# A change to a kernel

A Trainium2 kernel in Tile. Each change is traced through the code before it is run; then its result is given, and at the end why.

## The inputs

From the reference program:

~~~python
kernel_name = 'mk_conv_preact_d2_conv_nchw48_42d280'
~~~

The reference program's inputs, by name, type and shape:

~~~text
x: float32 [1, 48, 256, 256]
L0_conv_w_qkv: float32 [144, 48]
L0_conv_w_dw: float32 [144, 1, 3, 3]
L0_conv_temperature: float32 [8, 1, 1]
L0_conv_w_proj: float32 [48, 48]
L1_conv_Ws: float32 [3, 64, 64]
L1_conv_Hs: float32 [3, 64, 64]
L1_conv_Cs: float32 [3, 48, 48]
~~~

## The kernel

This version passes the check below. Parts that the changes do not touch are left out, as marked.

~~~python
import math
from contextlib import ExitStack
import concourse.bass as bass
import concourse.tile as tile
from concourse import mybir
from concourse._compat import with_exitstack
from concourse.masks import make_identity
F32 = mybir.dt.float32
F32R = mybir.dt.float32r
AF = mybir.ActivationFunctionType
ALU = mybir.AluOpType
AX = mybir.AxisListType
PSUM = bass.MemoryType.PSUM
DRAM = bass.MemoryType.DRAM
C = 48
H = W = 256
HALF = H // 2
P2 = 2 * C
SP3 = 4
PF = 128
KS = 4
KK = KS * KS
NH = 8
HD = C * KK // NH
NT = (H // KS) * (W // KS)
NBORDER = (H // KS + 2) * (W // KS + 2) - NT
EPS = 1e-5
TMAX = 60.0
CH = 7
CR = 9
HC = 3 * C // NH
NP1 = CH * HC
NZ = NP1 // 3
PX = W // KS
H0 = 2
M0 = (H0 - 1) * HC
M1 = (NH - H0) * HC
GROUPS = [(1, H0), (H0, NH)]
NOT = 2
SR = 4
TP = 256
T3 = 3
WS = 64
HE = HC // 3
SP1 = 3
BR = 16
BQ = 4
QR = HALF // 2
BI = (BR + 2) * HE
BN = 4 * PX
# ... lines 51 to 66 left out
):
# ... lines 68 to 70 left out
    const = ctx.enter_context(tc.tile_pool(name="const", bufs=1))
    dram = ctx.enter_context(tc.tile_pool(name="dram", bufs=1, space=DRAM))
    TR = 2 * CR * KS + (CH - 1) * CR * KS
    CN = CR * PX
    t1 = [dram.tile([(h1 - h0) * HC, TR, W + 2], F32, name=f"t1_{h0}") for h0, h1 in GROUPS]
    qkv = [None] + [dram.tile([3, 3, CH, HD, CN + PX], F32, name=f"qkv{h}") for h in range(1, NH)]
    t0 = dram.tile([HC, H + 2, W], F32, name="t0")
    qkv0 = dram.tile([3, 3, 4, HD, BQ, BN], F32, name="qkv0")
    os_ = dram.tile([NT // TP, C * KK, TP], F32, name="os_")
    x1s = dram.tile([C, H, W], F32, name="x1s")
    ident = const.tile([128, 128], F32, name="ident")
    make_identity(nc, ident)
    plain = const.tile([128, 2], F32, name="plain")
    nc.vector.memset(plain[:, 0:1], 0.0)
    nc.vector.memset(plain[:, 1:2], 1.0)
    border = const.tile([128, 1], F32, name="border")
    nc.vector.memset(border, math.log(NBORDER))
    ones = const.tile([1, 1], F32, name="ones")
    nc.vector.memset(ones, 1.0)
    tb = const.tile([1, NH], F32, name="tb")
    nc.gpsimd.dma_start(out=tb, in_=temp.rearrange("h a b -> (a b) h"))
    rows_of = [[slice(s * 64 + k, (s + 1) * 64, SP3) for k in range(3)] for s in range(2)]
    plain = const.tile([128, 2], F32, name="plain")
    nc.vector.memset(plain[:, 0:1], 0.0)
    nc.vector.memset(plain[:, 1:2], 1.0)
    gm = const.tile([PF, PF], F32, name="gm")
    wq = const.tile([PF, 64], F32, name="wq")
    nc.vector.memset(wq, 0.0)
    wr = const.tile([64 + C, M1], F32, name="wr")
    wp = const.tile([P2, PF], F32, name="wp")
    spread = const.tile([C, PF], F32, name="spread")
    same = const.tile([NP1, NP1], F32, name="same")
    nmul = const.tile([NP1, NH], F32, name="nmul")
    nadd = const.tile([NP1, 1], F32, name="nadd")
    nmul3 = const.tile([NP1, NH], F32, name="nmul3")
    taps = ExitStack()
    early_only = taps.enter_context(tc.tile_pool(name="diag", bufs=1, side="right"))
    fold = early_only.tile([PF, 64 + C], F32, name="fold")
    band = early_only.tile([BI, 3, 3, HD], F32, name="band")
    same4 = early_only.tile([HD, HD], F32, name="same4")
    temp0 = early_only.tile([HD, 1], F32, name="temp0")
    dws = w_dw.rearrange("(z h e) i a b -> z e h (i a b)", z=3, h=NH)
    with tc.tile_pool(name="ini", bufs=1, side="right") as ini, tc.tile_pool(name="ips", bufs=2, space=PSUM) as ips:
        one_half = ini.tile([C, 2, PF], F32, name="half")
        nc.vector.memset(one_half, 0.0)
        twice = ini.tile([C, 64 + C], F32, name="twice")
        nc.vector.memset(twice, 0.0)
        w48 = ini.tile([C, 3 * C], F32, name="w48")
        nc.gpsimd.dma_start(out=w48, in_=w_qkvT)
        g48 = ini.tile([C, C], F32, name="g48")
        nc.gpsimd.dma_start(out=g48, in_=gmat[0:C, 0:C])
        p48 = ini.tile([C, C], F32, name="p48")
# ... lines 123 to 130 left out
        def through(lhsT, rhs, more=()):
            ps = ips.tile([128, 512], F32, name="ips")
            ps = ps[: lhsT.shape[1], : rhs.shape[1]]
            pairs = [(lhsT, rhs), *more]
            for i, (a, b) in enumerate(pairs):
                nc.tensor.matmul(ps, lhsT=a, rhs=b, start=(i == 0), stop=(i + 1 == len(pairs)))
            return ps
        def by_head(w, h0, h1):
            return w.rearrange("p (z h e) -> p z h e", z=3, h=NH)[:, :, h0:h1]
        def mixed(w, n):
            return w[:, : n * HC].rearrange("p (h z e) -> p z h e", h=n, z=3)
        ps = through(spread, w48)
        for h in range(H0):
            to = wq[:, : HC * SP1].rearrange("p (z e u) -> p z e u", z=3, u=SP1)[:, :, :, h]
            nc.vector.tensor_copy(to, by_head(ps, h, h + 1).rearrange("p z h e -> p z (h e)"))
        ps = through(twice, w48)
        nc.vector.tensor_copy(mixed(wr, NH - H0), by_head(ps, H0, NH))
        nc.vector.tensor_copy(fold, through(one_half[:, 0], twice))
        gs = ini.tile([C, PF], F32, name="gs")
        nc.vector.tensor_copy(gs, through(g48, spread))
        nc.vector.tensor_copy(gm, through(spread, gs))
        wt = ini.tile([C, 2, P2], F32, name="wt")
        nc.vector.memset(wt, 0.0)
        ps = ips.tile([128, 512], F32, name="ips")
# ... lines 155 to 158 left out
        w27 = ini.tile([HE, 3, 9], F32, name="w27")
        for z in range(3):
            nc.gpsimd.dma_start(out=w27[:, z, :], in_=dws[z][:, 0, :])
        pick6 = ini.tile([HE, BR + 2, HE], F32, name="pick6")
# ... lines 163 to 165 left out
        dwk = ini.tile([BI, 3, 3, 3], F32, name="dwk")
# ... lines 167 to 170 left out
        moved = ini.tile([BI, 3, HD], F32, name="moved")
# ... lines 172 to 185 left out
        pick4 = ini.tile([4, 4, HD // 4], F32, name="pick4")
# ... lines 187 to 191 left out
        tabs = const.tile([1, 2], F32, name="tabs")
        nc.vector.tensor_reduce(tabs[:, 0:1], tb, AX.X, ALU.max)
        nc.vector.tensor_reduce(tabs[:, 1:2], tb, AX.X, ALU.min, negate=True)
        tlarge = const.tile([1, 1], F32, name="tlarge")
        nc.vector.tensor_reduce(tlarge, tabs, AX.X, ALU.max)
        large = const.tile([1, 1], mybir.dt.int32, name="large")
        nc.vector.tensor_single_scalar(large, tlarge, TMAX, ALU.is_gt)
        pick = ini.tile([2 * CH, NP1], F32, name="pick")
# ... lines 200 to 206 left out
        pk = ips.tile([128, 512], F32, name="ips")[:NP1, :NP1]
        nc.tensor.matmul(pk, lhsT=pick, rhs=pick, start=True, stop=True)
        nc.vector.tensor_copy(same, pk)
        row = ini.tile([1, NH + 1, NP1], F32, name="row")
# ... lines 211 to 218 left out
        pr = ips.tile([128, 512], F32, name="ips")[:NP1, : NH + 1]
# ... lines 220 to 224 left out
        one4 = ini.tile([1, HD], F32, name="one4")
        nc.vector.memset(one4, 1.0)
        nc.vector.tensor_copy(temp0, through(one4, tb[:, 0:1]))
    def fill(t, eng, value=0.0):
        if eng is nc.scalar:
            _, a, b = t.shape
            src = plain[:, int(value) : int(value) + 1].rearrange("p (u v) -> p u v", u=1)
            eng.copy(t, src.to_broadcast([128, a, b]))
        else:
            eng.memset(t, value)
    dwt = const.tile([NP1, NH, 9], F32, name="dwt")
# ... lines 236 to 239 left out
    nmx = const.tile([128, NH * NT // 128], F32, name="nmx")
    nc.vector.memset(nmx, 0.0)
    mean0 = const.tile([PF, 1], F32, name="mean0")
    rstd0 = const.tile([PF, 1], F32, name="rstd0")
    mean1 = const.tile([PF, 1], F32, name="mean1")
    rstd1 = const.tile([PF, 1], F32, name="rstd1")
    bias = const.tile([128, 2], F32, name="bias")
    def group_stats(st, mean, rstd, pool, pspool, behind=lambda: None):
        mv = pool.tile([PF, 2], F32, name="mv")
        nc.vector.bn_aggr(mv, st.rearrange("p n s -> p (n s)"))
        pm = pspool.tile([PF, 1], F32, name="pm", tag="pstat")
# ... lines 251 to 253 left out
        d = pool.tile([PF, 1], F32, name="gsd")
        nc.vector.tensor_sub(d, mv[:, 0:1], mean)
        e = pool.tile([PF, 1], F32, name="gse")
        nc.vector.scalar_tensor_tensor(e, d, d, mv[:, 1:2], ALU.mult, ALU.add)
        pv = pspool.tile([PF, 1], F32, name="pv", tag="pstat")
        nc.tensor.matmul(pv, lhsT=gm, rhs=e, start=True, stop=True)
        behind()
        f = pool.tile([PF, 1], F32, name="gsf")
        nc.vector.tensor_scalar_add(f, pv, EPS)
        g = pool.tile([PF, 1], F32, name="gsg")
        nc.scalar.activation(g, f, AF.Sqrt)
        nc.vector.reciprocal(rstd, g)
    def both_halves(t, y, n):
        return [t[:, s * HALF + y : s * HALF + y + n, :] for s in range(2)]
    def begin(to, rows, engs, into=True):
        for k in range(3):
            for s in range(2):
                a, b = (to[rows_of[s][k]], rows[s][k::3])
                engs[s % len(engs)].dma_start(out=a if into else b, in_=b if into else a)
    order = [(3, 0), (3, 1), (2, 0), (2, 1), (1, 1), (1, 0), (0, 1), (0, 0)]
    def both_parts(t, k, y, n):
        yw, i = order[k]
        y += yw * WS + i * TP // PX * KS
        return [t[:, y + s * (WS // 2) : y + s * (WS // 2) + n, :] for s in range(2)]
    class Strip:
        def __init__(self, j):
            self.j = j
        def load(self):
            self.xs = cv.tile([64 + C, SR, W], F32, name="xs", bufs=2)
            for s, rows in enumerate(both_halves(xc, SR * self.j, SR)):
                nc.sync.dma_start(out=self.xs[s * 64 : s * 64 + C], in_=rows)
        def run(self, pool):
            self.ot = ots[self.j % len(ots)]
            for i in range(0, SR, 2):
                ps = pool.tile([128, 2, 512], F32, name="big")
# ... lines 289 to 303 left out
        def store(self):
            for s, rows in enumerate(both_halves(t1[1][:, 1:, :], SR * self.j, SR)):
                nc.sync.dma_start(out=rows, in_=self.ot[:, s])
    class Depthwise:
        def __init__(self, h, r):
            self.h, self.r = h, r
            self.pool, self.bufs = cv, 1
        def load(self):
            g = [i for i, (h0, h1) in enumerate(GROUPS) if h0 <= self.h < h1][0]
            c0 = (self.h - GROUPS[g][0]) * HC
            self.pad = self.pool.tile([NP1, KS + 2, W + 2], F32, name="pad", bufs=2 * self.bufs)
            rows = t1[g][c0 : c0 + HC, self.r * KS : self.r * KS + CH * CR * KS, :]
            rows = rows.rearrange("(z c) (j y) x -> z j c y x", z=3, j=CH)[:, :, :, : KS + 2, :]
            for z in range(3):
                nc.sync.dma_start(out=self.pad[z * NZ : (z + 1) * NZ], in_=rows[z])
        def first(self):
            self.acc = self.pool.tile([NP1, KS, W], F32, name="acc", bufs=2)
            nc.scalar.mul(self.acc, self.pad[:, 0:KS, 0:W], dwt[:, self.h, 0:1])
        def tap(self, tap):
            dy, dx = divmod(tap, 3)
            nc.vector.scalar_tensor_tensor(
                self.acc,
                self.pad[:, dy : dy + KS, dx : dx + W],
                dwt[:, self.h, tap : tap + 1],
                self.acc,
                ALU.mult,
                ALU.add,
            )
        def square(self):
            self.sq = self.pool.tile([NP1, KS, W], F32, name="sq", tag="t4", bufs=self.bufs)
            nc.scalar.activation(self.sq, self.acc, AF.Square)
        def reduce(self):
            self.ss = self.pool.tile([NP1, PX], F32, name="ss", bufs=self.bufs)
            nc.vector.tensor_reduce(self.ss, self.sq.rearrange("p a (x b) -> p x a b", b=KS), AX.XY, ALU.add)
        def norm(self):
            self.pn = one.tile([NP1, PX], F32, name="pn", tag="one")
            nc.tensor.matmul(self.pn, lhsT=same, rhs=self.ss, start=True, stop=True)
        def root(self):
            n = self.pool.tile([NP1, PX], F32, name="n", bufs=2)
            nc.vector.tensor_scalar_max(n, self.pn, 1e-24)
            y = self.pool.tile([NP1, PX], F32, name="y", bufs=2)
            nc.vector.tensor_scalar(
                y.bitcast(mybir.dt.int32), n.bitcast(mybir.dt.int32), -0.5, 1597463007.0, ALU.mult, ALU.add
            )
            z = self.pool.tile([NP1, PX], F32, name="z", bufs=self.bufs)
            nc.vector.tensor_mul(z, y, y)
            nc.vector.tensor_mul(z, z, n)
            nc.vector.scalar_tensor_tensor(z, z, -10.0 / 3.0, z, ALU.add, ALU.mult)
            nc.vector.scalar_tensor_tensor(y, z, 5.0, y, ALU.add, ALU.mult)
            nc.vector.tensor_mul(z, y, y)
            nc.vector.scalar_tensor_tensor(z, z, -0.5 * 0.375**2, n, ALU.mult, ALU.mult)
            nc.vector.scalar_tensor_tensor(y, z, 1.5, y, ALU.add, ALU.mult)
            nc.vector.tensor_scalar(y, y, nmul3[:, self.h : self.h + 1], nadd, ALU.mult, ALU.add)
            self.y = y
        def scale(self):
            acc = self.acc.rearrange("p a (x b) -> p a x b", b=KS)
            y = self.y.rearrange("p (u x v) -> p u x v", u=1, v=1).to_broadcast([NP1, KS, PX, KS])
            nc.vector.tensor_tensor(acc, acc, y, ALU.mult)
        def patches(self):
            self.o = self.pool.tile([NP1, KK, PX], F32, name="o", bufs=self.bufs)
            nc.scalar.copy(
                self.o.rearrange("p (a b) x -> p a b x", a=KS), self.acc.rearrange("p a (x b) -> p a b x", b=KS)
            )
        def high(self):
            self.oh = self.pool.tile([NP1, KK, PX], F32R, name="oh", bufs=self.bufs)
            nc.scalar.copy(self.oh, self.o)
        def low(self, eng=nc.vector):
            self.ol = self.pool.tile([NP1, KK, PX], F32R, name="ol", tag="t4", bufs=self.bufs)
            eng.tensor_sub(self.ol, self.o, self.oh.bitcast(F32))
        def store(self, parts=(0, 1, 2), eng=nc.gpsimd):
            px = slice(self.r * PX, (self.r + 1) * PX)
            for i in parts:
                p = slice(2 * NZ, NP1) if i == 2 else slice(0, 2 * NZ)
                eng.dma_start(
                    out=qkv[self.h][i].rearrange("z j (c k) n -> (z j c) k n", k=KK)[p, :, px],
                    in_=(self.o if i == 2 else (self.ol if i else self.oh).bitcast(F32))[p],
                )
    NB = NT // 128
    G = 2
    NM = NT // 512
    def load(to, h, i, z, n0, n1, eng=nc.sync, r0=0, r1=HD):
        if h == 0:
            b, n = divmod(n0, KS * BN)
            src = qkv0[i, z].rearrange("l r b n -> b r l n")[b, r0:r1, n // BN : (n + n1 - n0) // BN, :]
            eng.dma_start(out=to.rearrange("p (l n) -> p l n", n=BN), in_=src)
            return
        src = qkv[h][i, z]
        n = n0
        while n < n1:
            j = min(n // CN, CH - 1)
            m = min(n1, (j + 1) * CN if j < CH - 1 else NT)
            eng.dma_start(out=to[:, n - n0 : m - n0], in_=src[j, r0:r1, n - j * CN : m - j * CN])
            n = m
    def load_keys(kt, h, m, eng=nc.sync):
        col = m * 512, (m + 1) * 512
        to = kt.bitcast(F32)
        load(to[0:HD, 0, :], h, 0, 1, *col, eng)
        load(to[HD:128, 0, :], h, 1, 1, *col, eng, 0, 32)
        load(to[0:64, 1, :], h, 1, 1, *col, eng, 32)
        load(to[64:128, 1, :], h, 1, 1, *col, eng, 32)
    def load_queries(qt, h, g, eng=nc.sync):
        col = g * 256, (g + 1) * 256
        to = qt.bitcast(F32)
        for i in range(2):
            load(to[0:HD, i, :], h, i, 0, *col, eng)
            load(to[HD:128, i, :], h, i, 0, *col, eng, 0, 32)
            load(to[i * 64 : (i + 1) * 64, 2, :], h, i, 0, *col, eng, 32)
    def logits(ps, qt, kts, q0, j):
        for i in range(2):
            for r in range(3):
                nc.tensor.matmul(
                    ps[:, i, :],
                    lhsT=qt[:, r, q0 : q0 + 128],
                    rhs=kts[2 * j + i][:, r // 2, :],
                    start=(r == 0),
                    stop=(r == 2),
                )
    def depthwise_all(h):
        rows = [Depthwise(h, r) for r in range(CR + 1)]
        rows[0].load()
        for i, d in enumerate(rows):
            if i < CR:
                rows[i + 1].load()
            d.first()
            for t in range(1, 9):
                d.tap(t)
            for f in (d.square, d.reduce, d.norm, d.root, d.scale, d.patches, d.high, d.low, d.store):
                f()
    class Banded:
        def __init__(self, b, z):
            self.b, self.z = b, z
        def load(self):
            self.pad = pads[(self.b * 3 + (1, 0, 2).index(self.z)) % len(pads)]
            rows = t0[self.z * HE : (self.z + 1) * HE]
            for q in range(4):
                y = q * QR + self.b * BR
                nc.sync.dma_start(
                    out=self.pad[0 : BR * HE, q, 1 : W + 1], in_=rows[:, y : y + BR, :].rearrange("c y x -> y c x")
                )
            for y in range(BR, BR + 2):
                y0 = self.b * BR + y
                nc.sync.dma_start(
                    out=self.pad[y * HE : (y + 1) * HE, :, 1 : W + 1], in_=rows[:, y0 : y0 + 3 * QR + 1 : QR, :]
                )
        def taps(self, half):
            if half == 0:
                self.ps = pu.tile([HD, 2, 512], F32, name="bps")
            to = self.ps[:, half, :].rearrange("p (q k x) -> p q x k", q=2, k=KS)
            for dx in range(3):
                nc.tensor.matmul(
                    to,
                    lhsT=band[:, self.z, dx, :],
                    rhs=self.pad[:, half * 2 : half * 2 + 2, dx : dx + W].rearrange("p q (x k) -> p q x k", k=KS),
                    start=(dx == 0),
                    stop=(dx == 2),
                )
        def copy(self):
            self.o = un.tile([HD, KS, BN], F32, name="o4", bufs=4)
            nc.scalar.copy(
                self.o.rearrange("p k (q x) -> p q k x", q=4),
                self.ps.rearrange("p i (q k x) -> p (i q) k x", q=2, k=KS),
            )
        def square(self):
            self.sq = un.tile([HD, KS, BN], F32, name="sq4")
            nc.scalar.activation(
                self.sq.rearrange("p k n -> p (k n)"), self.o.rearrange("p k n -> p (k n)"), AF.Square
            )
        def reduce(self):
            nc.vector.tensor_add(self.sq[:, 0:2], self.sq[:, 0:2], self.sq[:, 2:4])
            self.ss = un.tile([HD, BN], F32, name="ss4", bufs=2)
            nc.vector.tensor_add(self.ss, self.sq[:, 0], self.sq[:, 1])
        def norm(self):
            self.pn = nps.tile([HD, BN], F32, name="pn4")
            nc.tensor.matmul(self.pn, lhsT=same4, rhs=self.ss, start=True, stop=True)
        def root(self):
            n = un.tile([HD, BN], F32, name="n4", bufs=2)
            nc.vector.tensor_scalar_max(n, self.pn, 1e-24)
            nc.scalar.activation(n, n, AF.Sqrt)
            y = un.tile([HD, BN], F32, name="y4", bufs=2)
            nc.vector.reciprocal(y, n)
            if self.z == 0:
                nc.vector.tensor_scalar_mul(y, y, temp0)
            y = y.rearrange("p (u n) -> p u n", u=1).to_broadcast([HD, KS, BN])
            nc.vector.tensor_tensor(self.o, self.o, y, ALU.mult)
        def high(self):
            self.oh = un.tile([HD, KS, BN], F32R, name="oh4", bufs=2)
            nc.scalar.copy(self.oh, self.o)
        def low(self):
            nc.vector.tensor_sub(self.o.bitcast(F32R), self.o, self.oh.bitcast(F32))
        def store(self, i, eng):
            o = self.o if i else self.oh.bitcast(F32)
            eng.dma_start(out=qkv0[i, self.z].rearrange("l (a k) b n -> b (l a) k n", k=KS)[self.b], in_=o)
    attention = ExitStack()
    def load_key(h, m, eng=nc.sync):
        keys[h, m] = ah.tile([128, 2, 512], F32R, name="kt", bufs=14)
        load_keys(keys[h, m], h, m, eng)
    def load_query(h, g, eng=nc.sync):
        queries[h, g] = ah.tile([128, 3, 256], F32R, name="qt", bufs=2)
        load_queries(queries[h, g], h, g, eng)
    def load_value(h, m, eng=nc.sync):
        vt = ah.tile([HD, 4 * 128], F32, name="vt")
        load(vt, h, 2, 2, m * 512, (m + 1) * 512, eng)
        values[h, m] = vt
    first_head, mixing, image = ExitStack(), ExitStack(), ExitStack()
    un = first_head.enter_context(tc.tile_pool(name="un", bufs=1, side="right"))
    xnp = image.enter_context(tc.tile_pool(name="xn", bufs=1))
    cst = image.enter_context(tc.tile_pool(name="cst", bufs=1))
    nps = mixing.enter_context(tc.tile_pool(name="nps", bufs=1, space=PSUM))
    pu = mixing.enter_context(tc.tile_pool(name="pu", bufs=3, space=PSUM))
    if True:
        zr = cst.tile([128, W + 2], F32, name="zr")
        nc.gpsimd.memset(zr, 0.0)
        for (h0, h1), t in zip(GROUPS, t1):
            for y in (0, H + 1):
                nc.gpsimd.dma_start(out=t[:, y, :], in_=zr[: (h1 - h0) * HC])
        for y in (0, H + 1):
            nc.gpsimd.dma_start(out=t0[:, y, :], in_=zr[:HC, 0:W])
        pads = [un.tile([BI, 4, W + 2], F32, name=f"bpad{i}") for i in range(3)]
        for t in pads:
            nc.gpsimd.memset(t[:, :, 0:1], 0.0)
            nc.gpsimd.memset(t[:, :, W + 1 : W + 2], 0.0)
        xr = xnp.tile([PF, HALF, W], F32, name="xr")
        parts = [8, 32, 32, 24, 12, 8, 8, 4]
        st0 = cst.tile([PF, HALF * W // 512, 6], F32, name="st0")
# ... lines 528 to 535 left out
        for g, w in enumerate((wq, wr)):
            if g:
                both = cst.tile([64 + C, 2], F32, name="both")
                pf = nps.tile([64 + C, 2], F32, name="pf", tag="pstat")
# ... lines 540 to 544 left out
            pb = nps.tile([128, 1], F32, name="pb0", tag="pstat")
# ... lines 546 to 551 left out
        OR = 4
        NQ1 = QR // OR
        def mix(n):
            for y in range(n * OR, (n + 1) * OR, 2):
                ps = pu.tile([128, 2, 512], F32, name="bps")
                for c in range(2):
                    for s in range(2):
                        r = slice(s * 64, (s + 1) * 64)
                        nc.tensor.matmul(
                            ps[c * 64 : (c + 1) * 64, s, :],
                            lhsT=wq[r],
                            rhs=xr[r, c * QR + y : c * QR + y + 2, :].rearrange("p a b -> p (a b)"),
                            start=True,
                            stop=True,
                        )
                dst = xr.rearrange("p (s y) x -> p s y x", s=2)[:, :, y : y + 2, :]
                src = ps.rearrange("p s (a b) -> p s a b", a=2)
                if y % OR:
                    nc.vector.tensor_scalar_add(dst, src, bias[:, 0:1])
                else:
                    nc.scalar.activation(dst, src, AF.Identity, bias=bias[:, 0:1])
        def keep(h, c, s, n, count, eng):
            y, m = n * OR, count * OR
            to = s * HALF + c * QR + y + 1
            to = t1[0][:, to : to + m, 1 : W + 1] if h else t0[:, to : to + m, :]
            p = c * 64 + h
            eng.dma_start(out=to, in_=xr[p : p + HC * SP1 - SP1 + 1 : SP1, s * QR + y : s * QR + y + m, :])
        def keep_first(n, count):
            for c in range(2):
                for s, eng in enumerate((nc.sync, nc.gpsimd)):
                    keep(0, c, s, n, count, eng)
        units = [Banded(b, z) for b in range(BQ) for z in (1, 0, 2)]
        LEAD = len(pads)
        KEYS = 8
        with tc.manual_schedule():
            mix(NQ1 - 1)
            keep_first(NQ1 - 1, 1)
            for n in range(0, NQ1 - 1):
                mix(n)
                if n % 2:
                    keep_first(n - 1, 2)
                if n == 5:
                    for u in units[:LEAD]:
                        u.load()
            keep_first(NQ1 - 2, 1)
            sides = t1[0].rearrange("c y x -> c (y x)")[:, W + 1 : W + 1 + (H + 1) * (W + 2)]
            sides = sides.rearrange("c (y x) -> c y x", x=W + 2)[:, :, 0:2]
            blank = st0.rearrange("p n s -> p (n s)")
            nc.gpsimd.memset(blank, 0.0)
            for y in range(0, H + 1, 192):
                n = min(192, H + 1 - y)
                nc.gpsimd.dma_start(
                    out=sides[:, y : y + n], in_=blank[:M0, : 2 * n].rearrange("c (y x) -> c y x", x=2)
                )
            second = [(c, s, b) for b in range(BQ) for c in range(2) for s in range(2)]
            for k in range(len(units) + 3):
                u, near, far = (units[i] if 0 <= i < len(units) else None for i in (k, k - 1, k - 2))
                near, far = (v if v and v.z < 2 else None for v in (near, far))
                if u:
                    u.taps(0)
                    u.taps(1)
                if near:
                    near.norm()
                if far:
                    far.high()
                    far.store(0, nc.scalar)
                    far.low()
                if u:
                    u.copy()
                    if u.z == 2:
                        u.store(2, nc.scalar)
                    else:
                        u.square()
                if near:
                    near.root()
                if u and u.z < 2:
                    u.reduce()
                if k + LEAD < len(units):
                    units[k + LEAD].load()
                if far:
                    far.store(1, nc.sync)
                for _ in range(2):
                    if second:
                        c, s, b = second.pop(0)
                        keep(1, c, s, b * BR // OR, BR // OR, nc.scalar)
                        if not second:
                            image.close()
                            keys, queries, values = {}, {}, {}
                            ah = attention.enter_context(tc.tile_pool(name="ahead", bufs=2))
                if KEYS <= k < KEYS + BQ - 1:
                    for m in range(2):
                        load_key(0, (k - KEYS) * 2 + m, nc.gpsimd)
                    if k == KEYS:
                        load_query(0, 0, nc.gpsimd)
                        for m in range(2):
                            load_value(0, m, nc.gpsimd)
                if k == len(units):
                    for m in range(2):
                        load_key(0, (BQ - 1) * 2 + m)
            mixing.close()
            first_head.close()
            taps.close()
            convolution = ExitStack()
            cv = convolution.enter_context(tc.tile_pool(name="cv", bufs=1, side="right"))
            NX = 3
            one = attention.enter_context(tc.tile_pool(name="one", bufs=2, space=PSUM))
            ots = [cv.tile([M1, 2, SR, W + 2], F32, name=f"ot{i}") for i in range(NOT)]
            def edges():
                for t in ots:
                    nc.gpsimd.memset(t[:, :, :, 0:1], 0.0)
                    nc.gpsimd.memset(t[:, :, :, W + 1 : W + 2], 0.0)
            with tc.If(nc.values_load(large) > 0):
                edges()
                with tc.tile_pool(name="sps", bufs=2, space=PSUM) as sps:
# ... lines 666 to 672 left out
                with tc.tile_pool(name="mk", bufs=4) as mk, tc.tile_pool(name="mq", bufs=2) as mq, tc.tile_pool(
                    name="mps", bufs=2, space=PSUM
                ) as mps:
                    for h in range(NH):
                        mx = mq.tile([128, NB, 4], F32, name="mx")
                        for j in range(4):
                            kts = {}
                            for m in range(2 * j, 2 * j + 2):
                                kts[m] = mk.tile([128, 2, 512], F32R, name="mkt")
                                load_keys(kts[m], h, m)
                            for nb in range(NB):
                                if nb % 2 == 0:
                                    qt = mq.tile([128, 3, 256], F32R, name="mqt")
                                    load_queries(qt, h, nb // 2)
                                ps = mps.tile([128, 2, 512], F32, name="mps")
                                logits(ps, qt, kts, nb % 2 * 128, j)
                                cut = mq.tile([128, 1024], F32, name="cut")
# ... lines 690 to 700 left out
    with tc.tile_pool(name="ae", bufs=3) as ae, tc.tile_pool(
        name="asm", bufs=6
    ) as asm, tc.tile_pool(name="ao", bufs=1) as ao, tc.tile_pool(name="big", bufs=3, space=PSUM) as big:
        NK = 4
        NS = 3
        LOADS = (1, 2, 4, 5, 7, 8)
        RP = TP // PX * KS
        NG = NB // G
        oaccs = {}
        def turn(h, m):
            ps = one.tile([128, 4, HD], F32, name="pst", tag="one")
            for i in range(4):
                nc.tensor.transpose(ps[:, i, :], values[h, m][:, i * 128 : (i + 1) * 128], ident[:HD, :HD])
            vT = ah.tile([128, 4, HD], F32, name="vT", bufs=8)
            nc.scalar.copy(vT, ps)
            values[h, m] = vT
        def scores(h, *nbs, behind=None):
            blocks = []
            for nb in nbs:
                b = h * NB + nb
                e = ae.tile([128, NT], F32, name="e")
                zs = asm.tile([128, 5], F32, name="zs")
# ... lines 723 to 725 left out
            for j in range(4):
                for h, nb, e, zs in blocks:
                    b = h * NB + nb
                    ps = big.tile([128, 2, 512], F32, name="big")
# ... lines 730 to 740 left out
        def normalised(h, nb, e, zs):
            zt = asm.tile([128, 1], F32, name="zt")
            nc.vector.tensor_reduce(zt, zs, AX.X, ALU.add)
            rz = asm.tile([128, 1], F32, name="rz")
            nc.vector.reciprocal(rz, zt)
            vn = asm.tile([128, HD], F32, name="vn")
            nc.vector.tensor_scalar_mul(vn, values[h, nb // 4][:, nb % 4, :], rz)
            return e, vn
        def parts_of(slot):
            q, j = divmod(slot, NS)
            return q * (NS + 1) + j, q * (NS + 1) + NS, j
        def weigh(h, g, blocks, pair):
            ps = big.tile([128, 2, 512], F32, name="big")
# ... lines 754 to 765 left out
            if g == 0:
                oaccs[h, pair] = ao.tile([128, 2, 512], F32, name="oacc", bufs=4)
# ... lines 768 to 770 left out
            if h == NH - 1 and g == NG - 1 and pair == 2:
                oaccs[h, pair] = pe.tile([128, 2, 512], F32, name="last")
            nc.vector.tensor_add(oaccs[h, pair], ps, old)
        def store(h, pair):
            T = 512 // TP
            for u in range(2):
                m, last, j = parts_of(2 * pair + u)
                for p0, p1, n, c in ((0, HD, m, 0), (HD, 128, last, j * 32)):
                    if h == 0:
                        b, l = n // 2, n % 2 * 2
                        rows = os_.rearrange("(q w) r (l x) -> w r l q x", w=4, x=PX)[b % 2 * 2 + b // 2]
                        for v in range(2):
                            nc.gpsimd.dma_start(
                                out=rows[c : c + p1 - p0, l + v],
                                in_=oaccs[h, pair][p0:p1, u, v * BN : (v + 1) * BN].rearrange("c (q x) -> c q x", q=4),
                            )
                        continue
                    rows = os_.rearrange("(w t v) c n -> w v t c n", v=2, t=T)[n // 2, n % 2]
                    rows = rows[:, h * HD + c : h * HD + c + p1 - p0, :]
                    eng = (nc.sync, nc.scalar, nc.gpsimd)[(2 * pair + u) % 3] if h == NH - 1 else nc.gpsimd
                    eng.dma_start(
                        out=rows.rearrange("t c n -> c t n"),
                        in_=oaccs[h, pair][p0:p1, u, :].rearrange("c (t n) -> c t n", t=T),
                    )
        def load_pot0(ki, half, c0, c1, eng):
            w, i = order[0]
            src = os_[(w * 2 + i) * 2 + half].rearrange("(c k) n -> c k n", k=KK)
            r = half * C
            eng.dma_start(out=pot0[ki][r + c0 : r + c1], in_=src[c0:c1, ki * KS : (ki + 1) * KS, :])
# ... lines 800 to 802 left out
        with tc.manual_schedule():
# ... lines 804 to 806 left out
            for h in range(NH):
                more = h + 1 < NH
                rows = {r: Depthwise(h + 1, r) for r in range(CR + 1)} if more else {}
                for g in range(NG):
                    p, d, n = rows.get(g - 2), rows.get(g - 1), rows.get(g)
                    if not more and g == 0:
                        convolution.close()
                        early = ExitStack()
                        pe = early.enter_context(tc.tile_pool(name="pe", bufs=1, side="right"))
                        xts = [pe.tile([PF, RP, W], F32, name=f"xt{t}") for t in range(NX)]
                        for t in xts:
                            nc.gpsimd.memset(t, 1.0)
                        pot0 = [ah.tile([128, 2, 512], F32R, name="kt", bufs=14) for _ in range(KS)]
# ... lines 820 to 900 left out
        st1 = pe.tile([PF, HALF * W // 512, 6], F32, name="st1")
        seen = []
        def project(k, pot, part, xt, new):
            R = xt.shape[1]
            PY = R // KS
# ... lines 906 to 921 left out
        def in_big(n):
            ps = big.tile([128, 2, 512], F32, name="big")
            return ps.rearrange("p a (b x) -> p (a b) x", x=W)
# ... lines 925 to 927 left out
    l1c = ctx.enter_context(tc.tile_pool(name="l1c", bufs=1))
    NP = TP
    lx = ctx.enter_context(tc.tile_pool(name="lx", bufs=1))
    HW = WS // 2
    PR = 8
    NPC = HW // PR
    CF = 64
    units = [(yw, xh) for yw in range(H // WS) for xh in range(2)]
    pieces = lx.tile([64 + CF, NPC + 1, PR, W], F32, name="lxq")
    def piece(yw, i):
        return pieces[:, (yw * NPC + i) % (NPC + 1)]
    def load_piece(yw, i, s, y, n, eng):
        y0 = yw * WS + s * HW + i * PR + y
        for k in range(3):
            eng.dma_start(out=piece(yw, i)[rows_of[s][k], y : y + n, :], in_=x1s[k::3, y0 : y0 + n, :])
    with tc.tile_pool(name="pjx", bufs=1) as pjx, tc.tile_pool(name="pj", bufs=1) as pj, tc.tile_pool(name="pjs", bufs=1) as pjs, tc.tile_pool(
        name="pps", bufs=3, space=PSUM
    ) as pps, tc.tile_pool(name="pp1", bufs=1, space=PSUM) as pp1:
        ov = os_.rearrange("(t s) (c k) n -> t (s c) k n", s=2, k=KK)
        pxts = [pjx.tile([PF, r, W], F32, name=f"pxt{t}") for t, r in enumerate((RP, RP, PR))]
        pots = [pj.tile([P2, KK, NP], F32, name=f"pot{t}") for t in range(3)]
# ... lines 949 to 952 left out
        c48 = pjs.tile([C, T3 * C], F32, name="c48")
        nc.scalar.dma_start(out=c48.rearrange("c (t d) -> c t d", t=T3), in_=Cs.rearrange("t c d -> c t d"))
        csn = l1c.tile([64 + CF, T3 * C], F32, name="csn")
        pcs = pp1.tile([64 + CF, T3 * C], F32, name="pcs", tag="pstat")
        nc.tensor.matmul(pcs, lhsT=spread, rhs=c48, start=True, stop=True)
        nc.vector.tensor_copy(csn, pcs)
        at = pjs.tile([64, PF], F32, name="at")
# ... lines 960 to 962 left out
        def both_pieces(i):
            return pieces[:, i : i + 2].rearrange("p a y x -> p (a y) x")
        xus = [[xts[1]], [xts[2]], [pxts[0]], [pxts[1]], [pieces[:, NPC], pxts[2]], [both_pieces(2)]]
        xus.append([pieces[:, 0], pieces[:, 1]])
        for k, xus_k in enumerate(xus, 1):
# ... lines 968 to 970 left out
            if k >= NX:
                for part, xt in enumerate(xus_k):
                    R = xt.shape[1]
                    begin(xt, both_parts(xc, k, part * R, R), (nc.sync, nc.scalar))
            for part, xt in enumerate(xus_k):
                project(
# ... lines 977 to 980 left out
                    lambda n: pps.tile([PF, n, W], F32, name="pps"),
                )
        busy = pps.tile([PF, KS, 128], F32, name="pps")
        def occupy(rhs):
            n = rhs.free_size()
            nc.tensor.matmul(
                busy.rearrange("p k n -> p (k n)")[:, :n], lhsT=ident[: rhs.shape[0], :PF], rhs=rhs, start=True, stop=True
            )
        with tc.manual_schedule(engines={mybir.EngineType.PE}):
# ... lines 990 to 994 left out
            mcol = pjs.tile([64, PF], F32, name="mcol")
# ... lines 996 to 998 left out
            pb1 = pp1.tile([PF, T3 * C], F32, name="pb1")
# ... lines 1000 to 1003 left out
    with tc.tile_pool(name="lz", bufs=2) as lz, tc.tile_pool(name="lr", bufs=6) as lr, tc.tile_pool(name="ly", bufs=2) as ly, tc.tile_pool(name="ps1", bufs=2, space=PSUM) as ps1, tc.tile_pool(
        name="ps2", bufs=1, space=PSUM
    ) as ps2, tc.tile_pool(name="ps3", bufs=1, space=PSUM) as ps3:
        wsb = lz.tile([128, T3, WS], F32, name="wsb", bufs=1)
        hsb = lz.tile([128, T3, WS], F32, name="hsb", bufs=1)
# ... lines 1009 to 1012 left out
        NQ = 3
        NU = len(units)
        rts, zts, parts = {}, {}, {}
        def load_rows(yw, q, s, c, n, eng):
            if (yw, q) not in rts:
                rts[yw, q] = lr.tile([128, 8, W], F32, name="lrt")
            c0 = s * 24 + q * 8 + c
            eng.dma_start(
                out=rts[yw, q][s * WS : (s + 1) * WS, c : c + n, :],
                in_=x1s[c0 : c0 + n, yw * WS : (yw + 1) * WS, :].rearrange("c y x -> y c x"),
            )
        loads = []
        turns = dram.tile([1, 256], F32, name="turns")
        taken = []
        def rows_later(yw, q):
            if yw < H // WS:
                for s in range(2):
                    for c in (0, 4):
                        loads.append(lambda s=s, c=c: load_rows(yw, q, s, c, 4, nc.sync))
        def piece_later(n):
            yw, i = divmod(n, NPC)
            if yw < H // WS:
                for s in range(2):
                    for y in range(0, PR, PR // 2):
                        loads.append(lambda s=s, y=y: load_piece(yw, i, s, y, PR // 2, nc.sync))
        def begin_load(behind):
            if loads and behind is not None:
                n = len(taken)
                taken.append(nc.sync.dma_start(out=turns[:, n : n + 1], in_=behind))
                loads.pop(0)()
        def over_c(u):
            yw, xh = units[u]
            zt = zts[u] = lz.tile([128, T3 * C, WS], F32, name="lzt")
            zv = zt.rearrange("p k (s y) -> p s y k", s=2)
            for p in range(NPC):
                xq = piece(yw, p)
                for g, (y0, n) in enumerate(((0, 3), (3, 3), (6, 2))):
                    pa = ps1.tile([128, 2, 512], F32, name="pa")
# ... lines 1051 to 1067 left out
        def over_w(u, q, t):
            end = u == NU - 1
            pb = (ps1 if end else ps2).tile([128, 2, 512], F32, name="pb2", tag="pa" if end else "pb2")
# ... lines 1071 to 1086 left out
        def over_h(u, q):
            pc = ps3.tile([128, 2, 512], F32, name="pc")
# ... lines 1089 to 1113 left out
        with tc.manual_schedule():
# ... lines 1115 to 1121 left out
            for u in range(NU):
                yw, xh = units[u]
                ahead = over_c(u + 1) if u + 1 < NU else iter(())
                for q in range(NQ):
                    if xh == 1:
                        rows_later(yw + 1, q)
                    parts[u, q] = ly.tile([128, T3, 1024], F32, name="lyt")
# ... lines 1129 to 1138 left out
def kernel(**inputs):
# ... lines 1140 to 1164 left out
    for name, a in given:
        a = _np.ascontiguousarray(a)
        arrays[f"in_{name}_dram"] = a
        args.append(nc.dram_tensor(f"in_{name}_dram", a.shape, mybir.dt.from_np(a.dtype), kind="ExternalInput").ap())
    args.append(nc.dram_tensor("out_0_dram", (1, C, H, W), F32, kind="ExternalOutput").ap())
# ... lines 1170 to 1174 left out
~~~

## The check

Each version is built for the chip and then run in the instruction-level simulator with its race detector on. The run must end, and the outputs must be finite and agree with the reference within bounds. A version can fail by a data race, a semaphore race, a deadlock, NaN or inf, wrong values, a read of memory that it has not written, or a refusal by the build. The simulator fills memory that was never written with NaN and refuses most reads of bytes that still belong to an earlier tile. Tile gives a tile its slot at its first write; tiles of one tag take their slots in the order in which the code first writes them, while other ready work may be reordered; a deadlock over slots is found when the kernel is built. The race detector takes semaphore waits and drains, with what follows from them, as order. Queue order serves between TensorE's matmuls and transposes, except in the row-tile case below; on another engine it does not order a compute instruction's write after an earlier compute instruction's read, whatever the distance. It also counts as data races, when nothing orders them, two engines on one PSUM bank and 32-partition quadrant, reads included; two matmuls from different row tiles of one tiling mode into one bank and quadrant; and two Pool instructions in which different Q7 cores both read or both write the same 16 partitions, the cores being counted from each operand's start partition. A wait on an engine's compute instruction covers its earlier compute instructions. Most reads of SBUF or PSUM bytes last written under another tensor's name are refused, padding included.

## Change 1, to the kernel above

~~~diff
--- before.py
+++ after.py
@@ -33,16 +33,14 @@
 NZ = NP1 // 3
 PX = W // KS
 H0 = 2
-M0 = (H0 - 1) * HC
+M0 = H0 * HC
 M1 = (NH - H0) * HC
-GROUPS = [(1, H0), (H0, NH)]
 NOT = 2
 SR = 4
 TP = 256
 T3 = 3
 WS = 64
 HE = HC // 3
-SP1 = 3
 BR = 16
 BQ = 4
 QR = HALF // 2
@@ -72,9 +70,9 @@
     dram = ctx.enter_context(tc.tile_pool(name="dram", bufs=1, space=DRAM))
     TR = 2 * CR * KS + (CH - 1) * CR * KS
     CN = CR * PX
-    t1 = [dram.tile([(h1 - h0) * HC, TR, W + 2], F32, name=f"t1_{h0}") for h0, h1 in GROUPS]
+    t1 = dram.tile([M1, TR, W + 2], F32, name="t1")
     qkv = [None] + [dram.tile([3, 3, CH, HD, CN + PX], F32, name=f"qkv{h}") for h in range(1, NH)]
-    t0 = dram.tile([HC, H + 2, W], F32, name="t0")
+    t0 = dram.tile([HC, H0, TR, W + 2], F32, name="t0")
     qkv0 = dram.tile([3, 3, 4, HD, BQ, BN], F32, name="qkv0")
     os_ = dram.tile([NT // TP, C * KK, TP], F32, name="os_")
     x1s = dram.tile([C, H, W], F32, name="x1s")
@@ -141,7 +139,7 @@
             return w[:, : n * HC].rearrange("p (h z e) -> p z h e", h=n, z=3)
         ps = through(spread, w48)
         for h in range(H0):
-            to = wq[:, : HC * SP1].rearrange("p (z e u) -> p z e u", z=3, u=SP1)[:, :, :, h]
+            to = wq[:, :M0].rearrange("p (z e u) -> p z e u", z=3, u=H0)[:, :, :, h]
             nc.vector.tensor_copy(to, by_head(ps, h, h + 1).rearrange("p z h e -> p z (h e)"))
         ps = through(twice, w48)
         nc.vector.tensor_copy(mixed(wr, NH - H0), by_head(ps, H0, NH))
@@ -302,20 +300,23 @@
                     bias=bias[:M1, 1:2],
                 )
         def store(self):
-            for s, rows in enumerate(both_halves(t1[1][:, 1:, :], SR * self.j, SR)):
+            for s, rows in enumerate(both_halves(t1[:, 1:, :], SR * self.j, SR)):
                 nc.sync.dma_start(out=rows, in_=self.ot[:, s])
     class Depthwise:
         def __init__(self, h, r):
             self.h, self.r = h, r
             self.pool, self.bufs = cv, 1
         def load(self):
-            g = [i for i, (h0, h1) in enumerate(GROUPS) if h0 <= self.h < h1][0]
-            c0 = (self.h - GROUPS[g][0]) * HC
             self.pad = self.pool.tile([NP1, KS + 2, W + 2], F32, name="pad", bufs=2 * self.bufs)
-            rows = t1[g][c0 : c0 + HC, self.r * KS : self.r * KS + CH * CR * KS, :]
+            r = slice(self.r * KS, self.r * KS + CH * CR * KS)
+            c0 = (self.h - H0) * HC
+            rows = t0[:, self.h, r, :] if self.h < H0 else t1[c0 : c0 + HC, r, :]
             rows = rows.rearrange("(z c) (j y) x -> z j c y x", z=3, j=CH)[:, :, :, : KS + 2, :]
             for z in range(3):
                 nc.sync.dma_start(out=self.pad[z * NZ : (z + 1) * NZ], in_=rows[z])
+            if self.h < H0:
+                for x in (0, W + 1):
+                    nc.gpsimd.memset(self.pad[:, :, x : x + 1], 0.0)
         def first(self):
             self.acc = self.pool.tile([NP1, KS, W], F32, name="acc", bufs=2)
             nc.scalar.mul(self.acc, self.pad[:, 0:KS, 0:W], dwt[:, self.h, 0:1])
@@ -430,20 +431,19 @@
             for f in (d.square, d.reduce, d.norm, d.root, d.scale, d.patches, d.high, d.low, d.store):
                 f()
     class Banded:
-        def __init__(self, b, z):
-            self.b, self.z = b, z
+        def __init__(self, k, b, z):
+            self.b, self.z, self.pad = b, z, pads[k % len(pads)]
         def load(self):
-            self.pad = pads[(self.b * 3 + (1, 0, 2).index(self.z)) % len(pads)]
-            rows = t0[self.z * HE : (self.z + 1) * HE]
+            rows = t0[self.z * HE : (self.z + 1) * HE, 0]
             for q in range(4):
                 y = q * QR + self.b * BR
                 nc.sync.dma_start(
-                    out=self.pad[0 : BR * HE, q, 1 : W + 1], in_=rows[:, y : y + BR, :].rearrange("c y x -> y c x")
+                    out=self.pad[0 : BR * HE, q, 1 : W + 1], in_=rows[:, y : y + BR, 1 : W + 1].rearrange("c y x -> y c x")
                 )
             for y in range(BR, BR + 2):
                 y0 = self.b * BR + y
                 nc.sync.dma_start(
-                    out=self.pad[y * HE : (y + 1) * HE, :, 1 : W + 1], in_=rows[:, y0 : y0 + 3 * QR + 1 : QR, :]
+                    out=self.pad[y * HE : (y + 1) * HE, :, 1 : W + 1], in_=rows[:, y0 : y0 + 3 * QR + 1 : QR, 1 : W + 1]
                 )
         def taps(self, half):
             if half == 0:
@@ -513,12 +513,10 @@
     if True:
         zr = cst.tile([128, W + 2], F32, name="zr")
         nc.gpsimd.memset(zr, 0.0)
-        for (h0, h1), t in zip(GROUPS, t1):
-            for y in (0, H + 1):
-                nc.gpsimd.dma_start(out=t[:, y, :], in_=zr[: (h1 - h0) * HC])
         for y in (0, H + 1):
-            nc.gpsimd.dma_start(out=t0[:, y, :], in_=zr[:HC, 0:W])
-        pads = [un.tile([BI, 4, W + 2], F32, name=f"bpad{i}") for i in range(3)]
+            nc.gpsimd.dma_start(out=t0.rearrange("c h y x -> (c h) y x")[:, y, :], in_=zr[:M0])
+            nc.gpsimd.dma_start(out=t1[:, y, :], in_=zr[:M1])
+        pads = [un.tile([BI, 4, W + 2], F32, name=f"bpad{i}") for i in range(4)]
         for t in pads:
             nc.gpsimd.memset(t[:, :, 0:1], 0.0)
             nc.gpsimd.memset(t[:, :, W + 1 : W + 2], 0.0)
@@ -570,84 +568,75 @@
                     nc.vector.tensor_scalar_add(dst, src, bias[:, 0:1])
                 else:
                     nc.scalar.activation(dst, src, AF.Identity, bias=bias[:, 0:1])
-        def keep(h, c, s, n, count, eng):
+        def keep(n, count):
             y, m = n * OR, count * OR
-            to = s * HALF + c * QR + y + 1
-            to = t1[0][:, to : to + m, 1 : W + 1] if h else t0[:, to : to + m, :]
-            p = c * 64 + h
-            eng.dma_start(out=to, in_=xr[p : p + HC * SP1 - SP1 + 1 : SP1, s * QR + y : s * QR + y + m, :])
-        def keep_first(n, count):
             for c in range(2):
                 for s, eng in enumerate((nc.sync, nc.gpsimd)):
-                    keep(0, c, s, n, count, eng)
-        units = [Banded(b, z) for b in range(BQ) for z in (1, 0, 2)]
+                    to = s * HALF + c * QR + y + 1
+                    eng.dma_start(
+                        out=t0.rearrange("c h y x -> (c h) y x")[:, to : to + m, 1 : W + 1],
+                        in_=xr[c * 64 : c * 64 + M0, s * QR + y : s * QR + y + m, :],
+                    )
+        K, Q, V = 1, 0, 2
+        turns = [(0, K), (0, Q), (0, V), (1, K), (1, Q), (1, V), (2, K), (2, Q), (3, K), (3, Q), (2, V), (3, V)]
+        units = [Banded(k, *bz) for k, bz in enumerate(turns)]
         LEAD = len(pads)
-        KEYS = 8
+        FIRST = 12
         with tc.manual_schedule():
             mix(NQ1 - 1)
-            keep_first(NQ1 - 1, 1)
-            for n in range(0, NQ1 - 1):
+            keep(NQ1 - 1, 1)
+            for n in range(0, FIRST):
                 mix(n)
                 if n % 2:
-                    keep_first(n - 1, 2)
+                    keep(n - 1, 2)
                 if n == 5:
-                    for u in units[:LEAD]:
+                    for u in units[:3]:
                         u.load()
-            keep_first(NQ1 - 2, 1)
-            sides = t1[0].rearrange("c y x -> c (y x)")[:, W + 1 : W + 1 + (H + 1) * (W + 2)]
-            sides = sides.rearrange("c (y x) -> c y x", x=W + 2)[:, :, 0:2]
-            blank = st0.rearrange("p n s -> p (n s)")
-            nc.gpsimd.memset(blank, 0.0)
-            for y in range(0, H + 1, 192):
-                n = min(192, H + 1 - y)
-                nc.gpsimd.dma_start(
-                    out=sides[:, y : y + n], in_=blank[:M0, : 2 * n].rearrange("c (y x) -> c y x", x=2)
-                )
-            second = [(c, s, b) for b in range(BQ) for c in range(2) for s in range(2)]
-            for k in range(len(units) + 3):
-                u, near, far = (units[i] if 0 <= i < len(units) else None for i in (k, k - 1, k - 2))
+            for u in units[3:LEAD]:
+                u.load()
+            for k, u in enumerate(units):
+                near, far = (units[i] if i >= 0 else None for i in (k - 1, k - 2))
                 near, far = (v if v and v.z < 2 else None for v in (near, far))
-                if u:
-                    u.taps(0)
-                    u.taps(1)
+                u.taps(0)
+                u.taps(1)
                 if near:
                     near.norm()
                 if far:
                     far.high()
                     far.store(0, nc.scalar)
                     far.low()
-                if u:
-                    u.copy()
-                    if u.z == 2:
-                        u.store(2, nc.scalar)
-                    else:
-                        u.square()
+                u.copy()
+                if u.z == 2:
+                    u.store(2, nc.scalar)
+                else:
+                    u.square()
                 if near:
                     near.root()
-                if u and u.z < 2:
+                if u.z < 2:
                     u.reduce()
+                if far:
+                    far.store(1, nc.sync)
+                n = FIRST + k
+                if n < NQ1 - 1:
+                    mix(n)
+                    if n % 2:
+                        keep(n - 1, 2)
+                    if n == NQ1 - 2:
+                        keep(n, 1)
+                        image.close()
+                        keys, queries, values = {}, {}, {}
+                        ah = attention.enter_context(tc.tile_pool(name="ahead", bufs=2))
                 if k + LEAD < len(units):
                     units[k + LEAD].load()
-                if far:
-                    far.store(1, nc.sync)
-                for _ in range(2):
-                    if second:
-                        c, s, b = second.pop(0)
-                        keep(1, c, s, b * BR // OR, BR // OR, nc.scalar)
-                        if not second:
-                            image.close()
-                            keys, queries, values = {}, {}, {}
-                            ah = attention.enter_context(tc.tile_pool(name="ahead", bufs=2))
-                if KEYS <= k < KEYS + BQ - 1:
+                for b in range(BQ):
+                    if k == turns.index((b, K)) + 3:
+                        for m in range(2):
+                            load_key(0, b * 2 + m, nc.sync if b == BQ - 1 and m == 0 else nc.gpsimd)
+                if k == turns.index((0, Q)) + 3:
+                    load_query(0, 0, nc.gpsimd)
+                if k == turns.index((0, V)) + 3:
                     for m in range(2):
-                        load_key(0, (k - KEYS) * 2 + m, nc.gpsimd)
-                    if k == KEYS:
-                        load_query(0, 0, nc.gpsimd)
-                        for m in range(2):
-                            load_value(0, m, nc.gpsimd)
-                if k == len(units):
-                    for m in range(2):
-                        load_key(0, (BQ - 1) * 2 + m)
+                        load_value(0, m, nc.gpsimd)
             mixing.close()
             first_head.close()
             taps.close()
~~~

### Trace

1. The hunks, in order.
- Constants: `M0` goes from 18 to 36; `GROUPS` and `SP1` are removed.
- DRAM: `t1` becomes one tile [108, TR, 258]; `t0` becomes [18, 2, TR, 258]. TR = 72 + 216 = 288.
- `wq`: heads 0 and 1 are interleaved with stride `H0` = 2 in columns 0..35.
- `Strip.store`: `t1[1]` becomes `t1`.
- `Depthwise.load`: head 1 reads `t0[:, 1]`, then two GpSimd memsets clear `pad` columns 0 and 257.
- `Banded`: `pad` is chosen by turn index; loads read `t0[.., 0]`, columns 1..256.
- Border rows 0 and 257 are zeroed in the new shapes; `pads` grows from 3 to 4 tiles.
- `keep` stores both heads in one DMA. There is a new unit order and `FIRST` = 12. The `sides` zeroing DMA is removed. Three `mix` calls move into the unit loop, and `image.close()` and the key, query and value loads move.

2. Removed names. The printed uses of `GROUPS`, `SP1`, `KEYS` and `keep_first` are all rewritten. The bias lines 540 to 551 are left out. `pb` comes from `wq` in the loop `for g, w in enumerate((wq, wr))`, with no printed dependence on the stride.

3. Layout of `wq` against `t0`. Column index = (z·6 + e)·2 + h = c·2 + h, with c = z·6 + e. `mix` writes column j to partition `c * 64` + j. `keep` reads `xr[c * 64 : c * 64 + M0]` into `"c h y x -> (c h) y x"`, whose row is c·2 + h. The two orders agree, and h is adjacent to c in `t0`, so the merge is legal. Columns 36..63 of `wq` stay 0 from `memset(wq, 0.0)`.

4. Coverage of `keep`. QR = 64, OR = 4, NQ1 = 16. The calls:
- `keep(15, 1)` writes y 60..63.
- n = 1, 3, ..., 11 write y 0..47.
- In the loop, k = 0 runs `mix(12)`; k = 1 runs `mix(13)` and `keep(12, 2)` for y 48..55; k = 2 runs `mix(14)` and `keep(14, 1)` for y 56..59.
- All of y 0..63 are written in each quarter, at `t0` row quarter·64 + y + 1, which gives rows 1..256, columns 1..256. Rows 0 and 257 come from `zr[:M0]`, all 258 columns.

5. Does a `Banded.load` precede its rows? Block b reads `t0` rows q·64 + 16b up to q·64 + 16b + 17, that is y from 16b − 1 to 16b + 16.
- b = 0 needs y = 63 of the previous quarter (first `keep`) or row 0, and y ≤ 16. Units 0..2 load at n = 5, after `keep(4, 2)` has covered y ≤ 23.
- b = 1 needs y ≤ 32. Unit 3 loads after the first loop, with y ≤ 47 written. Units 4 and 5 load at k = 0 and 1.
- b = 2 needs y ≤ 48. Unit 6 loads at k = 2, after `keep(12, 2)` at k = 1.
- b = 3 needs y ≤ 63 and the next quarter's y = 0, or row 257. Unit 8 loads at k = 4, after `keep(14, 1)` at k = 2.
Every row is written earlier in trace order, and columns 1..256 are the only ones read.

6. Reuse of `pads`. Unit k + 4 shares `pads[k % 4]` with unit k, and `units[k + LEAD].load()` stands after `u.taps(1)` of unit k. The side columns are cleared for all four tiles by `for t in pads`.

7. The loop is now 12 trips with no tail. The last units with z < 2 are 8 (3, K) and 9 (3, Q). Unit 9 gets `norm` and `root` at k = 10, then `high`, `low` and both stores at k = 11. Units 10 and 11 are V and store at once. Nothing is dropped.

8. Slots. `o4` has `bufs=4`. Unit k's `o` is released at k + 2 by `far.store(1, ...)`, so three are live. With K, Q, K, Q at turns 6..9: `ss4` (2 slots) is read by `norm` one trip later, `oh4` (2) is stored in its own trip, and `sq4` is consumed by `reduce` in the same trip. In `pu`, tag `bps` has 3 slots of two banks each; `mix` tiles and unit tiles are each read right after being written, so no cycle forms.

9. Early loads from `qkv0`. `turns.index((b, K))` = 0, 3, 6, 8 gives k = 3, 6, 9, 11; the stores of those units end at k = 2, 5, 8, 10. Keys m = 2b, 2b + 1 start at n0 = 1024b and 1024b + 512, so `divmod(n0, KS * BN)` yields block b for both. The query loads at k = 4 (unit 1 is stored at k = 3). Values load at k = 5 (unit 2 is stored at k = 2). `ah` exists from k = 2. The keys take 8 of 14 slots.

10. SBUF. The fourth pad adds 4 · 258 · 4 = 4128 bytes per partition to `un`, beside `xr` at 131072 bytes. `un` totals about 16.5 + 16 + 4 + 8 + 6 KiB, roughly 51 KiB; the printed constant tiles are small. The total is under 208 KiB, by a margin that cannot be formed exactly.

11. Who writes columns 0 and 257 of `t0`, rows 1..256? In the passing code, head 1's tensor had them written by `nc.gpsimd.dma_start(out=sides[:, y : y + n], in_=blank...)`. That block is removed. `keep` writes `1 : W + 1` only, and `zr` covers rows 0 and 257 only. These columns are never written.

12. Are they read? For h = 1, `rows = t0[:, self.h, r, :]` takes all 258 columns. With r = 0: j = 0 reads rows 0..5, and j = 6 reads 216..221. With r = 9: j = 6 reads 252..257, inside the written rows. The first load, `Depthwise(1, 0).load()`, issues `nc.sync.dma_start(out=self.pad[...], in_=rows[z])` and reads column 0 and column 257 of rows 1..5, which nothing wrote.

13. What follows from that read? The simulator fills never-written memory with NaN, so the DMA copies NaN into `pad` columns 0 and 257. The memsets `self.pad[:, :, x : x + 1]` are traced after the three DMAs and overlap them, so Tile orders the write after the write. `first` and `tap` read after the memsets and see zeros. The NaN reaches no arithmetic. The refusal rule concerns bytes last written under another tensor's name. `t0` is a DRAM tile in a pool that stays open for the whole kernel, and no earlier tile held those bytes. The passing code never reads unwritten DRAM in the printed lines. The check does list a read of unwritten memory as a failure, so this access stays open as a risk.

14. The new memsets' neighbours. The two Pool instructions cover partitions 0..125 from start 0, so each Q7 core writes its own 16 partitions in both. The columns are disjoint. The earlier readers of the slot are covered through the DMAs that precede the memsets.

15. Removed waits. `blank` aliased `st0`, and its removal frees `image.close()` of nothing it needed. The last reader of `xr` is `keep(14, 1)`, on the line before `image.close()`.

16. Weighing. Layout, row coverage, slot counts and load order all close. The riskiest new access is head 1's full-width load of `t0`, which moves never-written DRAM columns into `pad`. `nc.gpsimd.memset(self.pad[:, :, x : x + 1], 0.0)` closes it for values. If the simulator flags the DMA's read itself, the failure is an unwritten read on every schedule. Under the stated NaN-fill behaviour it is only overwritten, and the version is forecast to pass narrowly, with an unwritten read as the main alternative.

Verdict before the run: it passes the check (chance of passing: 52 in 100).

### Result

The version produced NaN or inf.

~~~text
NonfiniteError: t0_68 has 492 nan elements, 0.7567368032484312%
~~~

## Trying a fix

Steps 11 to 13 found it. `t0_68` reports one `rows[z]` of head 1 at r = 0: 42 · 6 · 258 = 65016 elements, of which 504 − 12 = 492 are unwritten. The DMA's read itself is refused, so head 1 must load columns 1 to 256 only.

~~~diff
--- before.py
+++ after.py
@@ -314,5 +314,11 @@
             rows = rows.rearrange("(z c) (j y) x -> z j c y x", z=3, j=CH)[:, :, :, : KS + 2, :]
             for z in range(3):
-                nc.sync.dma_start(out=self.pad[z * NZ : (z + 1) * NZ], in_=rows[z])
+                if self.h < H0:
+                    for y in range(KS + 2):
+                        nc.sync.dma_start(
+                            out=self.pad[z * NZ : (z + 1) * NZ, y, 1 : W + 1], in_=rows[z][:, :, y, 1 : W + 1]
+                        )
+                else:
+                    nc.sync.dma_start(out=self.pad[z * NZ : (z + 1) * NZ], in_=rows[z])
             if self.h < H0:
                 for x in (0, W + 1):
~~~

The loads now touch only columns that `keep` or `zr` wrote, and the two memsets supply columns 0 and 257 of `pad`. Loading row by row keeps each source at three dimensions, as in `Banded.load`. It takes 18 DMAs per load instead of 3. The memsets no longer overlap these DMAs, so they need their own wait for the slot's earlier readers, which Tile should supply. A fault in later, unreached code is the remaining risk. Chance of passing: 82 in 100.

The patched version passed the check.

The run confirms that narrowing head 1's source cures the read of unwritten DRAM; the patched version was not run on a chip. It also bears out that the two memsets, no longer behind overlapping DMAs, are ordered after the slot's earlier readers. The change's memsets and merged `keep` stay. The price is 18 DMAs in place of 3 for each of head 1's loads. No other printed load needs the same narrowing. The try's "must" is too strong: by the code, zeroing columns 0 and 257 of head 1 in `t0` before the loads, as the `sides` DMAs did for `t1[0]`, would also keep NaN out of the source.

## Why change 1 failed

The deciding rule follows from the message, whose count fits one `rows[z]`, and from the passing patch: the simulator stops on NaN in the data that a DMA moves, even if the destination is overwritten later. Before the change, the `sides` DMA had zeroed columns 0 and 257 of head 1's tensor in DRAM, so a full-width load was safe.

By the code only the checker objects: the memsets replace those columns before `first` and `tap` read them (chip not run).

The trace in hindsight. Steps 11 and 12 found the fault. Step 13 then set against it that "The NaN reaches no arithmetic", which is true but does not decide, and left the access open as a risk; step 16 concluded "Under the stated NaN-fill behaviour it is only overwritten". The unchecked assumption was that the finiteness check looks only at arithmetic and outputs. The check lists "NaN or inf" as a failure of its own, without limiting it to the outputs, and the load moves the NaN on every schedule. The passing kernel's `sides` DMA, which zeroed these columns in DRAM before any load, was the printed sign.

Step 16's alternative, "an unwritten read", named the right access; as never-written DRAM holds NaN, it was reported as `NonfiniteError`. The trace named no second fault, and the patched version showed none.

To carry over. When a change replaces the zeroing of padding in a DRAM tile by a memset after the load, compare the columns that the load's source covers with the columns that earlier DMAs wrote. In this simulator a DMA whose source includes never-written float32 DRAM fails as NaN, even if the destination is overwritten before use.
